# A change to a kernel

A Trainium2 kernel in raw Bass. Each change is traced through the code before it is run; then its result is given, and at the end why.

## The inputs

The reference program's inputs, by name, type and shape:

~~~text
x: float32 [8, 64, 256]
ctx_768: float32 [8, 1024, 192]
L0_xattn_Wq: float32 [256, 256]
L0_xattn_bq: float32 [256]
L0_xattn_Wk: float32 [192, 256]
L0_xattn_bk: float32 [256]
L0_xattn_Wv: float32 [192, 256]
L0_xattn_bv: float32 [256]
L0_attn_Wc_down: float32 [256, 128]
L0_attn_Wq_up: float32 [128, 256]
L0_attn_Wkv_up: float32 [128, 32]
L0_attn_Wc_proj: float32 [256, 256]
L0_ffn_gate_w: float32 [256, 8]
L0_ffn_w1: float32 [8, 256, 1024]
L0_ffn_w2: float32 [8, 1024, 256]
L1_xattn_Wq: float32 [256, 1024]
L1_xattn_Wk: float32 [192, 1024]
L1_xattn_Wv: float32 [192, 1024]
L1_xattn_Wo: float32 [1024, 256]
L1_xattn_bo: float32 [256]
L1_attn_Wq: float32 [256, 256]
L1_attn_bq: float32 [256]
L1_attn_Wk: float32 [256, 256]
L1_attn_bk: float32 [256]
L1_attn_Wv: float32 [256, 256]
L1_attn_bv: float32 [256]
L1_attn_Wr: float32 [256, 512]
L1_attn_br: float32 [512]
L1_attn_Wo: float32 [256, 256]
L1_attn_bo: float32 [256]
L1_ffn_w_router: float32 [256, 16]
L1_ffn_w_fc: float32 [16, 256, 128]
L1_ffn_w_gate: float32 [16, 256, 128]
L1_ffn_w_proj: float32 [16, 128, 256]
L2_xattn_Wq: float32 [256, 1024]
L2_xattn_Wk: float32 [192, 1024]
L2_xattn_Wv: float32 [192, 1024]
L2_xattn_Wo: float32 [1024, 256]
L2_xattn_bo: float32 [256]
L2_attn_Wq: float32 [256, 256]
L2_attn_Wk: float32 [256, 256]
L2_attn_Wv: float32 [256, 256]
L2_attn_Wo: float32 [256, 256]
L2_ffn_waff: float32 [8, 256]
L2_ffn_W1: float32 [8, 256, 1024]
L2_ffn_b1: float32 [8, 1024]
L2_ffn_W2: float32 [8, 1024, 256]
L2_ffn_b2: float32 [8, 256]
L2_ffn_affinity_threshold: float32 []
L3_xattn_ln1_g: float32 [256]
L3_xattn_ln1_b: float32 [256]
L3_xattn_ln2_g: float32 [192]
L3_xattn_ln2_b: float32 [192]
L3_xattn_Wq: float32 [256, 256]
L3_xattn_bq: float32 [256]
L3_xattn_Wk: float32 [192, 256]
L3_xattn_bk: float32 [256]
L3_xattn_Wv: float32 [192, 256]
L3_xattn_bv: float32 [256]
L3_xattn_Wo: float32 [256, 256]
L3_xattn_bo: float32 [256]
L3_attn_W_qkv: float32 [768, 256]
L3_attn_W_out: float32 [256, 256]
L3_ffn_Win: float32 [256, 64]
L3_ffn_bin_: float32 [64]
L3_ffn_W1: float32 [64, 16]
L3_ffn_b1: float32 [64, 16]
L3_ffn_W2: float32 [64, 16]
L3_ffn_b2: float32 [64]
L3_ffn_Wout: float32 [64, 256]
L3_ffn_bout: float32 [256]
~~~

## The kernel

This version passes the check below. Parts that the changes do not touch are left out, as marked.

~~~python
import numpy as np
import concourse.bass as bass
from concourse import mybir
from contextlib import ExitStack
F32 = mybir.dt.float32
BF16 = mybir.dt.bfloat16
F16 = mybir.dt.float16
ALU = mybir.AluOpType
ACT = mybir.ActivationFunctionType
X = mybir.AxisListType.X
B, S, D = 8, 64, 256
LK, DC = 1024, 192
TOK = B * S
NT = TOK // 128
KT = LK // 128
D2 = DC - 128
HB, DHB = 16, 64
NPAIR = HB // 2
# ... lines 19 to 34 stand in the diff
CW = {}
_at = 0
for _name, _width in (
    ("ident", 128), ("ones", 128), ("same", 128), ("tri", 128), ("delta", 64), ("causal", 64),
    ("bcausal", 128), ("bfull", 128), ("before", 64), ("slot32", 32), ("slot16", 16), ("rev8", 8),
    ("rev16", 16), ("nhalf", 64), ("half", 8),
# ... lines 41 to 48 left out
def build(nc, widths, units_d, const_d, ctx_d, x_d, out_d, last_layer):
    ctx = ExitStack()
    with ctx:
        sem = lambda name: ctx.enter_context(nc.semaphore(name))
        consts_loaded, out_stored, x_final, x_loaded = sem("consts_loaded"), sem("out_stored"), sem("x_final"), sem("x_loaded")
        units_used = sem("units_used")
        dve_step, pool_step = sem("dve_step"), sem("pool_step")
        ln_T, ln_rstd, ln_stats, ln_xn = sem("ln_T"), sem("ln_rstd"), sem("ln_stats"), sem("ln_xn")
        ln_xnT_act, ln_xnT_dve = sem("ln_xnT_act"), sem("ln_xnT_dve")
        layer_out = sem("layer_out")
# ... lines 59 to 64 stand in the diff
        na_PTH, na_PTL, na_S = sem("na_PTH"), sem("na_PTL"), sem("na_S")
        na_T, na_Z, na_ZT, na_ZTs = sem("na_T"), sem("na_Z"), sem("na_ZT"), sem("na_ZTs")
        na_Zs, na_kb, na_kbs, na_max = sem("na_Zs"), sem("na_kb"), sem("na_kbs"), sem("na_max")
# ... lines 68 to 96 left out
        slot_loaded = [sem(f"slot{n}_loaded") for n in range(NSLOT)]
        stage_loaded = [sem(f"stage{n}_loaded") for n in range(STAGES)]
        sb = lambda name, shape, dt=F32: ctx.enter_context(nc.sbuf_tensor(name, shape, dt))
        CN = sb("ctx_keys", [128, B * KT, 2 * DC], F16)
        CT = sb("ctx_T", [128, 3, B * LK], F16)
        ident16 = sb("ident16", [128, 128], F16)
        ring = sb("ring", [128, NSLOT, SLOT])
        cst = sb("cst", [128, NCONST])
# ... lines 105 to 111 stand in the diff
        def C(name, rows=slice(0, 128)):
            at, width = CW[name]
            return cst[rows, at:at + width]
        def wv(at, *dims, rows=slice(0, 128)):
            n = int(np.prod(dims))
            assert at + n <= WORK
            ap = wk[rows, at:at + n]
            if len(dims) == 2:
                ap = ap.rearrange("p (a b) -> p a b", b=dims[1])
            if len(dims) == 3:
                ap = ap.rearrange("p (a b c) -> p a b c", b=dims[1], c=dims[2])
            if len(dims) == 4:
                ap = ap.rearrange("p (a b c d) -> p a b c d", b=dims[1], c=dims[2], d=dims[3])
            return ap
        def wh(at, *dims, rows=slice(0, 128)):
            n = int(np.prod(dims))
            assert n % 2 == 0 and at + n // 2 <= WORK
            ap = wk[rows, at:at + n // 2].bitcast(F16)
            if len(dims) == 2:
                ap = ap.rearrange("p (a b) -> p a b", b=dims[1])
            if len(dims) == 3:
                ap = ap.rearrange("p (a b c) -> p a b c", b=dims[1], c=dims[2])
            return ap
        def unit(name, at, *dims, rows=slice(0, 128)):
            n = int(np.prod(dims))
            assert at + n <= widths[name], (name, at, dims)
            ap = ring[rows, UIDX[name] % NSLOT, at:at + n]
            if len(dims) == 2:
                ap = ap.rearrange("p (a b) -> p a b", b=dims[1])
            if len(dims) == 3:
                ap = ap.rearrange("p (a b c) -> p a b c", b=dims[1], c=dims[2])
            return ap
        def bank(n, *dims, rows=slice(0, 128), at=0):
            m = int(np.prod(dims))
            nb = max(1, (at + m + 511) // 512)
            ap = ps[rows, n:n + nb, :].rearrange("p a b -> p (a b)")[:, at:at + m]
            if len(dims) == 2:
                ap = ap.rearrange("p (a b) -> p a b", b=dims[1])
            if len(dims) == 3:
                ap = ap.rearrange("p (a b c) -> p a b c", b=dims[1], c=dims[2])
            if len(dims) == 4:
                ap = ap.rearrange("p (a b c d) -> p a b c d", b=dims[1], c=dims[2], d=dims[3])
            return ap
        def half(par):
            return slice(64 * par, 64 * par + 64)
        def mm(out, lhsT, rhs, start=True, stop=True):
            return PE.matmul(out, lhsT, rhs, start=start, stop=stop)
        ident = C("ident")
        st6 = sb("st6", [128, NT, 6])
# ... lines 161 to 167 stand in the diff
        XAL = wh(8448, 2, 256)
        XZ = wv(8704, 2, DC)
        XZT = wv(9088, 2, 256)
        XNM, XRS, XRI = wv(9600, 4), wv(9604, 4), wv(9608, 4)
        NAH, NAL = wh(0, 2, TOK), wh(512, 2, TOK)
        NCR, ONES16 = wh(8192, TOK, rows=slice(0, 33)), wh(8448, TOK, rows=slice(0, 33))
# ... lines 174 to 236 left out
        AT_Q, AT_A, AT_S = 0, 3, 7
        block = ctx.enter_context(nc.Block())
        @block.sync
        def _(sp):
# ... lines 241 to 243 left out
            def load(n):
                nonlocal at
                name = UNITS[n]
                if n >= NSLOT:
                    sp.wait_ge(units_used, n - NSLOT + 1)
                w = widths[name]
                sp.dma_start(ring[:, n % NSLOT, 0:w], units_d[at:at + 128 * w].rearrange("(p w) -> p w", p=128)) \
                    .then_inc(slot_loaded[n % NSLOT], 16)
# ... lines 252 to 274 left out
        def _(pool):
            pool.wait_ge(consts_loaded, 16)
            def rsqrt(n, src, dst, cols, eps):
                pool.wait_ge(ln_stats, n + 1)
# ... lines 279 to 288 stand in the diff
                if l == 8:
                    pool.wait_ge(L2f_norms2, 2)
                    POOL.tensor_tensor(RA, RA, C("half")[:, 0:NT], ALU.pow).then_inc(L2f_norms, 1)
                    POOL.tensor_tensor(RS1, RS1, C("half")[:, 0:8], ALU.pow).then_inc(L2f_norms, 1)
                    for g in range(NGROUP):
                        pool.wait_ge(cx_stats, g + 1)
                        r = PRS[:, g % 2, :]
                        POOL.tensor_scalar(r, PMV[:, g % 2, :, 1], 1e-5, None, ALU.add).then_inc(pool_step, 1)
                        pool.wait_ge(pool_step, n + g + 1)
                        POOL.tensor_tensor(r, r, C("nhalf")[:, 0:GROUP], ALU.pow).then_inc(cx_rstd, 1)
        @block.scalar
        def _(act):
            act.wait_ge(consts_loaded, 16)
            def layernorm(key, affine=None):
                act.wait_ge(ln_T, LNT[key] + 1)
                if affine is None:
                    ACTE.copy(xnT[:, 0, :], ps[:, 0, :]).then_inc(ln_xnT_act, 1)
                else:
                    g, b = affine
                    ACTE.activation(xnT[:, 0, :], ps[:, 0, :], ACT.Identity, scale=C(g)[:, 0:1],
                                    bias=C(b)[:, 0:1]).then_inc(ln_xnT_act, 1)
            def wide(k):
                for r in range(0, NPAIR, 2):
                    act.wait_ge(xa_q, 8 * k + r + 1)
                    ACTE.mul(XQ[:, r, :], ps[:, r, :], DHB ** -0.5).then_inc(xa_qs, 1)
# ... lines 314 to 331 stand in the diff
                def batch(b, first, last):
                    t0 = 64 * k + 8 * b if isinstance(b, int) else b * 8 + 64 * k
                    for r in range(NPAIR):
# ... lines 335 to 345 stand in the diff
                    batch(b, False, False)
                batch(B - 1, False, True)
                t1 = 64 * (k + 1)
                spread(t1 - 1, 7, False)
                for r in (5, 6, 7):
                    heads(t1 - 8 + r, r, B - 1)
            def split_high(p, g):
# ... lines 353 to 356 left out
                ACTE.copy(CN[:, GROUP * g:GROUP * g + GROUP, 0:DC], stage(p, g)).then_inc(cx_hi, 1)
# ... lines 358 to 362 left out
            def narrow_high(k, parts=range(3)):
                for c in parts:
                    act.wait_ge(na_A, 3 * k + c + 1)
                    if c == 2:
                        ACTE.copy(NCR, bank(2, TOK, rows=slice(0, 33))).then_inc(na_AH, 1)
                    elif k == 0:
                        ACTE.copy(NAH[:, c, :], ps[:, c, :]).then_inc(na_AH, 1)
                    else:
                        ACTE.activation(NAH[:, c, :], ps[:, c, :], ACT.Identity,
                                        scale=C("L3x_g2")[:, c:c + 1]).then_inc(na_AH, 1)
# ... lines 373 to 390 stand in the diff
                    if i >= 1:
                        spread(i - 1)
                spread(NT - 1)
            def self16(k):
                scale = 0.25 if k == 0 else 48 ** -0.5
                for h in range(2):
                    for r in (0, 1, 4, 5):
                        act.wait_ge(sa_q, 8 * k + 4 * h + r // 2 + 1)
                        src = bank(r // 2, 256, at=256 * (r % 2))
                        if k == 0:
                            ACTE.copy(QC[:, r, :], src).then_inc(sa_qs_act, 1)
                        else:
                            ACTE.activation(QC[:, r, :], src, ACT.Identity,
                                            bias=C("L1a_bq")[:, r:r + 1]).then_inc(sa_qs_act, 1)
                    for r in (0, 1, 4, 5):
                        if k == 1:
                            act.wait_ge(sa_k, 4 * h + r // 2 + 1)
                            ACTE.activation(KC[:, r, :], bank(4 + r // 2, 256, at=256 * (r % 2)), ACT.Identity,
                                            bias=C("L1a_bk")[:, r:r + 1]).then_inc(sa_ks_act, 1)
                    for u in range(4):
                        t = 8 * k + 4 * h + u
                        if u >= 1:
                            act.wait_ge(sa_T, t)
                            ACTE.copy(PT[:, (u - 1) % 2, :], ps[:, 2 + (u - 1) % 2, :]).then_inc(sa_PT, 1)
                        act.wait_ge(sa_d, t + 1)
                        ACTE.activation(SC[:, u % 2, :], SC[:, u % 2, :], ACT.Exp, scale=scale).then_inc(sa_exp, 1)
                    act.wait_ge(sa_T, 8 * k + 4 * h + 4)
                    ACTE.copy(PT[:, 1, :], ps[:, 3, :]).then_inc(sa_PT, 1)
                    act.wait_ge(sa_y, 2 * k + h + 1)
                    ACTE.copy(YT[:, 0, 256 * h:256 * h + 256], ps[:, 4, 256 * h:256 * h + 256]).then_inc(sa_ys, 1)
            def self1(k):
                act.wait_ge(s1_q, 1 + k)
                ACTE.copy(SQ, bank(2, 2, TOK)).then_inc(s1_qs, 1)
                act.wait_ge(s1_v, 1 + k)
                ACTE.copy(SV[:, 0:2, :], bank(6, 2, D)).then_inc(s1_vs, 1)
                act.wait_ge(s1_d, 1 + k)
                ACTE.activation(SS, SS, ACT.Exp, scale=D ** -0.5).then_inc(s1_exp, 1)
                act.wait_ge(s1_T, 1 + k)
                ACTE.copy(SPT, bank(1, NT, 128)).then_inc(s1_PT, 1)
# ... lines 430 to 498 left out
            if last_layer > 8:
# ... lines 500 to 510 left out
                for e in range(8):
                    for f in range(8):
# ... lines 513 to 526 left out
                        ACTE.activation(EH[:, n % 4, :], ps[:, 4 + n % 2, :], ACT.Gelu,
                                        bias=C("L2f_b1")[:, n:n + 1]).then_inc(L2f_hs, 1)
# ... lines 529 to 538 left out
            if last_layer > 11:
                layernorm(11)
                act.wait_ge(L3f_ss, 1)
                for h in range(16):
                    if h >= 4:
                        act.wait_ge(L3f_acc, h - 3)
                    ACTE.activation(FT[:, h % 4, :], FS, ACT.Relu, scale=C("L3f_W1")[:, h:h + 1],
                                    bias=C("L3f_b1")[:, h:h + 1]).then_inc(L3f_relu, 1)
        @block.vector
        def _(dve):
            chain = [0]
            def link(ins):
                chain[0] += 1
                ins.then_inc(dve_step, 1)
                dve.wait_ge(dve_step, chain[0])
# ... lines 554 to 556 left out
            def layernorm(key, affine=None):
                n = LN[key]
                src = xn if key == "9b" else x
# ... lines 560 to 566 left out
                for i in range(NT):
                    DVE.tensor_scalar(xn[:, i, :], src[:, i, :], mv[:, i, 0:1], rstd[:, i:i + 1], ALU.subtract,
                                      ALU.mult).then_inc(ln_xn, 1)
# ... lines 570 to 575 left out
                else:
                    g, b = affine
                    DVE.tensor_scalar(xnT[:, 1, :], ps[:, 1, :], C(g)[:, 1:2], C(b)[:, 1:2], ALU.mult,
                                      ALU.add).then_inc(ln_xnT_dve, 1)
# ... lines 580 to 587 left out
            def wide(k):
                for r in range(1, NPAIR, 2):
                    dve.wait_ge(xa_q, 8 * k + r + 1)
                    DVE.tensor_scalar(XQ[:, r, :], ps[:, r, :], DHB ** -0.5, None, ALU.mult).then_inc(xa_qs, 1)
                def rowmax(t, r):
                    dve.wait_ge(xa_S, t + 1)
                    DVE.tensor_reduce(XNM[:, r % 4:r % 4 + 1], bank(2 * (r % 2), 1024), X, ALU.max,
                                      negate=True).then_inc(xa_max, 1)
# ... lines 596 to 630 stand in the diff
                batch(0, True, False)
                with dve.Fori(1, B - 1) as b:
                    batch(b, False, False)
# ... lines 634 to 640 stand in the diff
                ztrans(t1 - 1, 7)
            def context_stats(g):
# ... lines 643 to 655 left out
            def split_low(p, g):
                dve.wait_ge(cx_hi, NGROUP * p + g + 1)
                c = slice(GROUP * g, GROUP * g + GROUP)
                src = stage(p, g)
# ... lines 660 to 666 left out
            def narrow_queries(k, parts=range(2)):
                for c in parts:
# ... lines 669 to 671 left out
                    DVE.tensor_scalar(NQ[:, c, :], ps[:, 2 + c, :], C("L0x_bq" if k == 0 else "L3x_bq")[:, c:c + 1],
                                      D ** -0.5, ALU.add, ALU.mult).then_inc(na_qs, 1)
            def narrow_low(k, parts=range(3)):
                for c in parts:
                    dve.wait_ge(na_AH, 3 * k + c + 1)
                    if c == 2:
                        R = slice(32, 33)
                        DVE.tensor_tensor(NCR[R], bank(2, TOK, rows=R), NCR[R], ALU.subtract).then_inc(na_AL, 1)
                    elif k == 0:
                        DVE.tensor_tensor(NAL[:, c, :], ps[:, c, :], NAH[:, c, :], ALU.subtract).then_inc(na_AL, 1)
                    else:
                        DVE.scalar_tensor_tensor(NAL[:, c, :], ps[:, c, :], C("L3x_g2")[:, c:c + 1], NAH[:, c, :],
                                                 ALU.mult, ALU.subtract).then_inc(na_AL, 1)
            def narrow_max(k, i):
# ... lines 686 to 699 stand in the diff
                    c = slice(128 * i, 128 * i + 128)
                    if k == 0:
                        DVE.tensor_copy(NZT1[:, c], bank(7, 128)).then_inc(na_ZTs, 1)
                        DVE.tensor_copy(NZT2[0:D2, c], bank(7, 128, rows=slice(0, D2), at=128)).then_inc(na_ZTs, 1)
                    else:
                        DVE.tensor_scalar(NZT1[:, c], bank(7, 128), C("L3x_g2")[:, 0:1], C("L3x_b2")[:, 0:1],
                                          ALU.mult, ALU.add).then_inc(na_ZTs, 1)
                        DVE.tensor_scalar(NZT2[0:D2, c], bank(7, 128, rows=slice(0, D2), at=128),
# ... lines 708 to 723 stand in the diff
                        normalise(i - 2)
                spread(NT - 1)
                ztrans(NT - 3)
                normalise(NT - 2)
                ztrans(NT - 2)
                normalise(NT - 1)
                ztrans(NT - 1)
            def self16(k):
                for h in range(2):
                    for r in (2, 3, 6, 7):
                        dve.wait_ge(sa_q, 8 * k + 4 * h + r // 2 + 1)
                        src = bank(r // 2, 256, at=256 * (r % 2))
                        if k == 0:
                            DVE.tensor_copy(QC[:, r, :], src).then_inc(sa_qs_dve, 1)
                        else:
                            DVE.tensor_scalar(QC[:, r, :], src, C("L1a_bq")[:, r:r + 1], None,
                                              ALU.add).then_inc(sa_qs_dve, 1)
# ... lines 741 to 743 left out
                    else:
                        for r in (2, 3, 6, 7):
                            dve.wait_ge(sa_k, 4 * h + r // 2 + 1)
                            DVE.tensor_scalar(KC[:, r, :], bank(4 + r // 2, 256, at=256 * (r % 2)),
                                              C("L1a_bk")[:, r:r + 1], None, ALU.add).then_inc(sa_ks_dve, 1)
# ... lines 749 to 751 left out
                    for b in range(4):
                        for e in range(2):
                            R = half(e)
                            if k == 0:
                                src = bank(6, 4, 16, rows=R)[:, b:b + 1, :].to_broadcast([64, 8, 16])
                            else:
                                src = bank(6 + b // 2, 2, 8, 32, rows=R)[:, b % 2, :, 16 * e:16 * e + 16]
# ... lines 759 to 823 left out
                    link(DVE.tensor_tensor(RE, RE, C("before").unsqueeze(1).to_broadcast([128, 8, 64]), ALU.mult))
# ... lines 825 to 834 left out
            for g in range(NGROUP):
                if 0 <= g - AT_Q - 2 < 2:
                    narrow_queries(0, [g - AT_Q - 2])
                if 0 <= g - AT_A - 2 < 3:
# ... lines 839 to 844 stand in the diff
            spread_low(0, NGROUP - 2)
            spread_low(0, NGROUP - 1)
# ... lines 847 to 853 left out
            if last_layer > 2:
# ... lines 855 to 858 left out
                DVE.tensor_tensor(RP, bank(2, NT, 8), bc8(RA), ALU.subtract).then_inc(router_d, 1)
# ... lines 860 to 1066 left out
        def _(pe):
            def loaded(name):
                n = UIDX[name]
                pe.wait_ge(slot_loaded[n % NSLOT], 16 * (n // NSLOT + 1))
# ... lines 1071 to 1080 left out
            def project_out(l, banks, lhs, rhs, n, bias=None, ones=slice(0, 1), used=1):
                for i in range(NT):
# ... lines 1083 to 1088 left out
                    if i == NT - 1 and used:
                        pe.wait_ge(layer_out, 4 * l + 4)
                        pe.sem_inc(units_used, used)
# ... lines 1092 to 1105 left out
            def wide(k):
                L = "L1x" if k == 0 else "L2x"
                l = 3 if k == 0 else 6
                loaded(f"{L}_q")
                wq = unit(f"{L}_q", 0, 2, 1024)
                for r in range(NPAIR):
                    for c in range(2):
                        ins = mm(ps[:, r, :], wq[:, c, 128 * r:128 * r + 128], xnT[:, c, :], c == 0, c == 1)
                    ins.then_inc(xa_q, 1)
# ... lines 1115 to 1138 stand in the diff
                        kk = bass.ds(b * LK + 512 * n, 512)
                        mm(o, ah[:, 0:128], CT[:, 0, kk], True, False)
                        mm(o, ah[:, 0:128], CT[:, 2, kk], False, False)
                        mm(o, al[:, 0:128], CT[:, 0, kk], False, False)
                        mm(o, ah[:, 128:256], CT[:, 1, kk], False, False)
# ... lines 1144 to 1175 stand in the diff
                    if not first:
                        pe.wait_ge(xa_OT, t)
                    pe.wait_ge(xa_AL, before + 1)
                    for e in range(2):
                        o = bank(7, 64, rows=half(e), at=256)
# ... lines 1181 to 1186 left out
                def batch(b, first, last):
                    t0 = 64 * k + 8 * b if isinstance(b, int) else b * 8 + 64 * k
                    for r in range(NPAIR):
                        t = t0 + r
# ... lines 1191 to 1226 stand in the diff
                loaded(ua)
                for c in parts:
                    for d in range(2):
                        ins = mm(ps[:, 2 + c, :], wq[:, d, 128 * c:128 * c + 128], xnT[:, d, :], d == 0, d == 1)
                    ins.then_inc(na_q, 1)
            def narrow_keys(k, parts=range(3)):
                ua = "L0x_a" if k == 0 else "L3x_a"
                wkt = unit(ua, 512, 2, 256)
                kb = unit(ua, 1024, 2, 33) if k == 0 else NKB
                pe.wait_ge(na_qs, 2 * k + 2)
                for a in parts:
                    if a == 2 and k == 1:
                        pe.wait_ge(na_kbs, 2)
                    for c in range(2):
                        if a < 2:
                            ins = mm(ps[:, a, :], wkt[:, c, 128 * a:128 * a + 128], NQ[:, c, :], c == 0, c == 1)
                        else:
                            ins = mm(bank(2, TOK, rows=slice(0, 33)), kb[:, c, :], NQ[:, c, :], c == 0, c == 1)
                    ins.then_inc(na_A, 1)
            def narrow_scores(k, i, parts=range(4)):
# ... lines 1247 to 1253 stand in the diff
                    q = slice(64 * b, 64 * b + 64)
                    o = ps[half(par), 2 * (i % 2) + n, :]
                    kk = slice(b * LK + 512 * n, b * LK + 512 * n + 512)
# ... lines 1257 to 1262 left out
                    if part == 3:
                        ins.then_inc(na_S, 1)
            def narrow(k):
                ub = "L0x_b" if k == 0 else "L3x_b"
                wvv = unit(ub, 0, 2, D)
# ... lines 1268 to 1299 stand in the diff
                    PE.transpose(bank(7, 128, rows=slice(0, D2), at=128), XZ[:, i % 2, 128:DC], ident) \
                        .then_inc(na_ZT, 1)
                for i in range(NT + 2):
# ... lines 1303 to 1317 left out
                else:
# ... lines 1319 to 1324 left out
                    project_out(9, (2, 3, 4, 5), lambda c, i: NV[:, c, tile(i)], lambda c: wo[:, c, :], 2,
                                bias=unit(ub, 1024, D, rows=slice(0, 1)), used=2)
            def self16(k):
                l = 1 if k == 0 else 4
                for h in range(2):
# ... lines 1330 to 1373 left out
                    def scores(u):
# ... lines 1375 to 1378 left out
                        for par in range(2):
                            c = slice(64 * (2 * ii + par), 64 * (2 * ii + par) + 64)
                            R = slice(64 * j, 64 * j + (16 if k == 0 else 48))
# ... lines 1382 to 1385 left out
                    def attend(u):
                        t = 8 * k + 4 * h + u
                        ii, j = u // 2, u % 2
                        pe.wait_ge(sa_P, t + 1)
                        if u >= 2:
                            pe.wait_ge(sa_PT, t - 1)
                        for m in range(4):
                            ins = PE.transpose(bank(2 + u % 2, 128, at=128 * m), SC[:, u % 2, 128 * m:128 * m + 128],
                                               ident)
                        ins.then_inc(sa_T, 1)
                        pe.wait_ge(sa_PT, t + 1)
                        if u == 0:
                            pe.wait_ge(sa_vs, 2 * k + h + 1)
                        for par in range(2):
                            b = 2 * ii + par
                            for m in range(4):
                                ins = mm(bank(4 + j, 64, rows=slice(32 * m, 32 * m + 32), at=256 * h + 64 * b),
                                         VB[:, b, 4 * j + m, :], PT[:, u % 2, 128 * m + 64 * par:128 * m + 64 * par + 64])
                        if u == 3:
                            ins.then_inc(sa_y, 1)
# ... lines 1406 to 1415 left out
                else:
                    wo = unit("L1a_v", 512, 2, D)
                    project_out(4, (0, 1, 2, 3), lambda c, i: YT[:, c, tile(i)], lambda c: wo[:, c, :], 2,
                                bias=unit("L1a_v", 1280, D, rows=slice(0, 1)), used=3)
            def self1(k):
                L, l = ("L2a", 7) if k == 0 else ("L3a", 10)
# ... lines 1422 to 1455 left out
            for g in range(NGROUP):
# ... lines 1457 to 1461 left out
                if 0 <= g - AT_S < 8:
                    i, part = (g - AT_S) // 4, (g - AT_S) % 4
# ... lines 1464 to 1478 left out
            if last_layer > 2:
# ... lines 1480 to 1526 left out
                for i in range(NT):
                    for e in range(8):
                        R = slice(32 * i, 32 * i + 32)
# ... lines 1530 to 1720 left out
def packed(g):
    u = {}
    cat = lambda *a: np.concatenate(a, axis=1)
    def keys_transposed(wk):
        return chunks(np.concatenate([wk.T, wk.T[:, 128:DC]], axis=1))
# ... lines 1726 to 1742 left out
    u["L0a_b"] = chunks(order(g["L0_attn_Wc_proj"].T).T)
    for e in range(8):
        u[f"L0f_{e}_w1"] = chunks(g["L0_ffn_w1"][e])
        u[f"L0f_{e}_w2"] = chunks(g["L0_ffn_w2"][e])
        u[f"L2f_{e}_w1"] = chunks(g["L2_ffn_W1"][e])
# ... lines 1748 to 1761 stand in the diff
    def qr(q, r):
        p = np.zeros((q.shape[0], 16, 64), np.float32)
        p[:, :, 0:16] = q.reshape(-1, 16, 16)
        p[:, :, 16:48] = r.reshape(-1, 16, 32)
        return p.reshape(q.shape[0], 1024)
# ... lines 1767 to 1789 left out
    par, t = p // 64, p % 64
    same = par[:, None] == par[None, :]
# ... lines 1792 to 1851 left out
~~~

## The check

Each version is built for the chip and then run in the instruction-level simulator with its race detector on. The run must end, and the outputs must be finite and agree with the reference within bounds. A version can fail by a data race, a semaphore race, a deadlock, NaN or inf, wrong values, a read of memory that it has not written, or a refusal by the build. The simulator fills memory that was never written with NaN and refuses most reads of bytes that still belong to an earlier tile.

## Change 1, to the kernel above

~~~diff
--- before.py
+++ after.py
@@ -19,16 +19,16 @@
 LAYERS = 12
 CAP = 512
 SLOT = 2048
-NSLOT = 7
+NSLOT = 6
 GROUP = 4
 NGROUP = B * KT // GROUP
 STAGES = 6
 FIRST_STAGE_SLOT = NSLOT - STAGES // 2
 UNITS = ["L0x_a", "L0x_b", "L0a_a", "L0a_b"]
 UNITS += [f"L0f_{e}_{w}" for e in range(8) for w in ("w1", "w2")]
-UNITS += ["L1x_q", "L1x_k0", "L1x_k1", "L1x_v", "L1x_o", "L1a_q", "L1a_k", "L1a_v"]
+UNITS += ["L1x_q", "L1x_k", "L1x_v", "L1x_o", "L1a_q", "L1a_k", "L1a_v"]
 UNITS += [f"L1f_g{g}" for g in range(4)] + [f"L1f_p{g}" for g in range(2)]
-UNITS += ["L2x_q", "L2x_k0", "L2x_k1", "L2x_v", "L2x_o", "L2a", "L2f_b2"]
+UNITS += ["L2x_q", "L2x_k", "L2x_v", "L2x_o", "L2a", "L2f_b2"]
 UNITS += [f"L2f_{e}_{w}" for e in range(8) for w in ("w1", "w2")]
 UNITS += ["L3x_a", "L3x_b", "L3a", "L3f"]
 UIDX = {u: n for n, u in enumerate(UNITS)}
@@ -59,6 +59,7 @@
         xa_A, xa_AH, xa_AL, xa_O, xa_OT = sem("xa_A"), sem("xa_AH"), sem("xa_AL"), sem("xa_O"), sem("xa_OT")
         xa_P, xa_PTH, xa_PTL, xa_S = sem("xa_P"), sem("xa_PTH"), sem("xa_PTL"), sem("xa_S")
         xa_T, xa_Z, xa_ZT, xa_ZTs = sem("xa_T"), sem("xa_Z"), sem("xa_ZT"), sem("xa_ZTs")
+        xa_B, xa_PL, na_PL = sem("xa_B"), sem("xa_PL"), sem("na_PL")
         xa_Zs, xa_max, xa_q, xa_qs = sem("xa_Zs"), sem("xa_max"), sem("xa_q"), sem("xa_qs")
         xa_recip = sem("xa_recip")
         na_A, na_AH, na_AL, na_P = sem("na_A"), sem("na_AH"), sem("na_AL"), sem("na_P")
@@ -105,7 +106,7 @@
         x = sb("x", [128, NT, D])
         xn = sb("xn", [128, NT, D])
         xnT = sb("xnT", [128, 2, TOK])
-        WORK = 9800
+        WORK = 11080
         wk = sb("wk", [128, WORK])
         ps = ctx.enter_context(nc.psum_tensor("ps", [128, 8, 512], F32))
         PE, DVE, ACTE, POOL = nc.tensor, nc.vector, nc.scalar, nc.gpsimd
@@ -161,7 +162,10 @@
         mv = sb("mv", [128, NT, 2])
         rstd = sb("rstd", [128, 2 * NT])
         XQ = wv(0, NPAIR, TOK)
-        XP = wv(4096, 2, 1024)
+        XP = wv(4096, 1024)
+        PL = wh(5120, 2, 1024)
+        PH = wh(9800, 2, 1024)
+        XB = wv(10824, 2, 128)
         PTH = wh(6144, 2, KT, 128)
         PTL = wh(7168, 2, KT, 128)
         XAH = wh(8192, 2, 256)
@@ -279,10 +283,25 @@
                 POOL.tensor_scalar(dst, src, float(eps), None, ALU.add).then_inc(pool_step, 1)
                 pool.wait_ge(pool_step, n + 1 if n <= 8 else n + 1 + NGROUP)
                 POOL.tensor_tensor(dst, dst, C("nhalf")[:, 0:cols], ALU.pow).then_inc(ln_rstd, 1)
+            def block_diagonal(k):
+                pool.wait_ge(xa_qs, 8 * k + 8)
+                def batch(b, first):
+                    t0 = 64 * k + 8 * b if first else b * 8 + 64 * k
+                    for r in range(NPAIR):
+                        if not (first and r < 2):
+                            pool.wait_ge(xa_A, t0 + r - 1)
+                        POOL.tensor_tensor(XB[:, r % 2, :].rearrange("p (a b) -> p a b", b=64),
+                                           XQ[:, r, bass.ds(b * 64, 64)].unsqueeze(1).to_broadcast([128, 2, 64]),
+                                           C("same").rearrange("p (a b) -> p a b", b=64), ALU.mult).then_inc(xa_B, 1)
+                batch(0, True)
+                with pool.Fori(1, B) as b:
+                    batch(b, False)
             n = 0
             for l in range(last_layer):
                 rsqrt(n, mv[:, :, 1], rstd[:, 0:NT], NT, 1e-5)
                 n += 1
+                if l in (3, 6):
+                    block_diagonal(l // 3 - 1)
                 if l == 9:
                     rsqrt(n, mv[:, :, 1], rstd[:, 0:NT], NT, 1e-5)
                     n += 1
@@ -314,18 +333,22 @@
                 def queries(t, r):
                     act.wait_ge(xa_A, t + 1)
                     ACTE.copy(XAH[:, r % 2, :], bank(7, 256)).then_inc(xa_AH, 1)
-                def exp(t, r, first):
+                def exp(t, r, first, second):
                     act.wait_ge(xa_max, t + 1)
+                    m = XNM[:, r % 4:r % 4 + 1]
                     if not first:
-                        act.wait_ge(xa_T, 2 * t - 2)
-                    ACTE.activation(XP[:, r % 2, :], bank(2 * (r % 2), 1024), ACT.Exp, bias=XNM[:, r % 4:r % 4 + 1],
+                        act.wait_ge(xa_PL, t)
+                    ACTE.activation(XP, bank(2 * (r % 2), 1024), ACT.Exp, bias=m,
                                     accum_out=XRS[:, r % 4:r % 4 + 1]).then_inc(xa_P, 1)
+                    if not (first or second):
+                        act.wait_ge(xa_T, 2 * t - 3)
+                    ACTE.activation(PH[:, r % 2, :], bank(2 * (r % 2), 1024), ACT.Exp, bias=m).then_inc(xa_P, 1)
                 def spread(t, r, first):
                     if not first:
                         act.wait_ge(xa_Z, t - 1)
-                    for g in range(2):
-                        act.wait_ge(xa_T, 2 * t + g + 1)
-                        ACTE.copy(PTH[:, r % 2, 4 * g:4 * g + 4, :], bank(4 + g, 4, 128)).then_inc(xa_PTH, 1)
+                    act.wait_ge(xa_T, 2 * t + 1)
+                    ACTE.copy(PTH[:, r % 2, :, :], bank(4, 512).bitcast(F16).rearrange("p (a b) -> p a b", b=128)) \
+                        .then_inc(xa_PTH, 1)
                 def heads(t, r, b):
                     act.wait_ge(xa_O, t + 1)
                     ACTE.copy(XQ[:, r, bass.ds(b * 64, 64)], bank(7, 64, at=256)).then_inc(xa_OT, 1)
@@ -335,11 +358,11 @@
                         t = t0 + r
                         if not (last and r == NPAIR - 1):
                             queries(t + 1, r + 1)
+                        exp(t, r, first and r == 0, first and r == 1)
                         if not (first and r < 1):
                             spread(t - 1, (r - 1) % NPAIR, first and r < 3)
                         if not (first and r < 3):
                             heads(t - 3, (r - 3) % NPAIR, b if r >= 3 else b - 1)
-                        exp(t, r, first and r < 2)
                 queries(64 * k, 0)
                 batch(0, True, False)
                 with act.Fori(1, B - 1) as b:
@@ -373,18 +396,22 @@
             def narrow_exp(k, i):
                 t = 4 * k + i
                 act.wait_ge(na_max, t + 1)
+                if i >= 1:
+                    act.wait_ge(na_PL, t)
+                ACTE.activation(XP, bank(2 * (i % 2), 1024), ACT.Exp, bias=XNM[:, i:i + 1],
+                                accum_out=XRS[:, i:i + 1]).then_inc(na_P, 1)
                 if i >= 2:
-                    act.wait_ge(na_T, 2 * t - 2)
-                ACTE.activation(XP[:, i % 2, :], bank(2 * (i % 2), 1024), ACT.Exp, bias=XNM[:, i:i + 1],
-                                accum_out=XRS[:, i:i + 1]).then_inc(na_P, 1)
+                    act.wait_ge(na_T, 2 * t - 3)
+                ACTE.activation(PH[:, i % 2, :], bank(2 * (i % 2), 1024), ACT.Exp,
+                                bias=XNM[:, i:i + 1]).then_inc(na_P, 1)
             def narrow(k):
                 def spread(i):
                     t = 4 * k + i
                     if i >= 2:
                         act.wait_ge(na_Z, t - 1)
-                    for g in range(2):
-                        act.wait_ge(na_T, 2 * t + g + 1)
-                        ACTE.copy(PTH[:, i % 2, 4 * g:4 * g + 4, :], bank(4 + g, 4, 128)).then_inc(na_PTH, 1)
+                    act.wait_ge(na_T, 2 * t + 1)
+                    ACTE.copy(PTH[:, i % 2, :, :], bank(4, 512).bitcast(F16).rearrange("p (a b) -> p a b", b=128)) \
+                        .then_inc(na_PTH, 1)
                 for i in range(NT):
                     if k == 1 or i >= 2:
                         narrow_exp(k, i)
@@ -596,35 +623,46 @@
                 def queries(t, r):
                     dve.wait_ge(xa_AH, t + 1)
                     DVE.tensor_tensor(XAL[:, r % 2, :], bank(7, 256), XAH[:, r % 2, :], ALU.subtract).then_inc(xa_AL, 1)
-                def spread(t, r):
-                    for g in range(2):
-                        dve.wait_ge(xa_PTH, 2 * t + g + 1)
-                        c = slice(4 * g, 4 * g + 4)
-                        DVE.tensor_tensor(PTL[:, r % 2, c, :], bank(4 + g, 4, 128), PTH[:, r % 2, c, :],
-                                          ALU.subtract).then_inc(xa_PTL, 1)
+                def split(t, r, first):
+                    dve.wait_ge(xa_P, 2 * t + 2)
+                    if not first:
+                        dve.wait_ge(xa_T, 2 * t - 2)
+                    DVE.tensor_tensor(PL[:, r % 2, :], XP, PH[:, r % 2, :], ALU.subtract).then_inc(xa_PL, 1)
+                def spread(t, r, first):
+                    if not first:
+                        dve.wait_ge(xa_Z, t - 1)
+                    dve.wait_ge(xa_T, 2 * t + 2)
+                    DVE.tensor_copy(PTL[:, r % 2, :, :], bank(5, 512).bitcast(F16).rearrange("p (a b) -> p a b", b=128)) \
+                        .then_inc(xa_PTL, 1)
                 def normalise(t, r):
-                    dve.wait_ge(xa_P, t + 1)
-                    DVE.reciprocal(XRI[:, r % 4:r % 4 + 1], XRS[:, r % 4:r % 4 + 1]).then_inc(xa_recip, 1)
-                    dve.wait_ge(xa_recip, t + 1)
+                    dve.wait_ge(xa_P, 2 * t + 2)
+                    recip = XRI[:, r % 4:r % 4 + 1]
+                    DVE.reciprocal(recip, XRS[:, r % 4:r % 4 + 1]).then_inc(xa_recip, 1)
+                    dve.wait_ge(xa_recip, 2 * t + 1)
                     dve.wait_ge(xa_Z, t + 1)
-                    DVE.tensor_scalar(XZ[:, r % 2, :], bank(6, DC), XRI[:, r % 4:r % 4 + 1], None,
-                                      ALU.mult).then_inc(xa_Zs, 1)
+                    DVE.tensor_scalar(XZ[:, r % 2, :], bank(6, DC), recip, None, ALU.mult).then_inc(xa_recip, 1)
+                    dve.wait_ge(xa_recip, 2 * t + 2)
+                    for c, at in ((slice(128, DC), DC), (slice(0, 128), 256)):
+                        z = XZ[:, r % 2, c]
+                        DVE.scalar_tensor_tensor(z, bank(6, c.stop - c.start, at=at), recip, z, ALU.mult,
+                                                 ALU.add).then_inc(xa_Zs, 1)
                 def ztrans(t, r):
                     dve.wait_ge(xa_ZT, t + 1)
-                    DVE.tensor_copy(XZT[:, r % 2, 0:128], bank(6, 128, at=DC)).then_inc(xa_ZTs, 1)
-                    DVE.tensor_copy(XZT[0:D2, r % 2, 128:256], bank(6, 128, rows=slice(0, D2), at=DC + 128)) \
+                    DVE.tensor_copy(XZT[:, r % 2, 0:128], bank(6, 128)).then_inc(xa_ZTs, 1)
+                    DVE.tensor_copy(XZT[0:D2, r % 2, 128:256], bank(6, 128, rows=slice(0, D2), at=128)) \
                         .then_inc(xa_ZTs, 1)
                 def batch(b, first, last):
                     t0 = 64 * k + 8 * b if isinstance(b, int) else b * 8 + 64 * k
                     for r in range(NPAIR):
                         t = t0 + r
+                        rowmax(t, r)
                         if not (first and r < 3):
                             ztrans(t - 3, (r - 3) % NPAIR)
                         if not (last and r == NPAIR - 1):
                             queries(t + 1, r + 1)
-                        rowmax(t, r)
                         if not (first and r < 1):
-                            spread(t - 1, (r - 1) % NPAIR)
+                            spread(t - 1, (r - 1) % NPAIR, first and r < 3)
+                        split(t, r, first and r < 2)
                         if not (first and r < 2):
                             normalise(t - 2, (r - 2) % NPAIR)
                 queries(64 * k, 0)
@@ -634,7 +672,7 @@
                 batch(B - 1, False, True)
                 t1 = 64 * (k + 1)
                 ztrans(t1 - 3, 5)
-                spread(t1 - 1, 7)
+                spread(t1 - 1, 7, False)
                 normalise(t1 - 2, 6)
                 ztrans(t1 - 2, 6)
                 normalise(t1 - 1, 7)
@@ -686,14 +724,25 @@
                 dve.wait_ge(na_S, 4 * k + i + 1)
                 DVE.tensor_reduce(XNM[:, i:i + 1], bank(2 * (i % 2), 1024), X, ALU.max, negate=True) \
                     .then_inc(na_max, 1)
+            def narrow_split(k, i):
+                t = 4 * k + i
+                dve.wait_ge(na_P, 2 * t + 2)
+                if i >= 2:
+                    dve.wait_ge(na_T, 2 * t - 2)
+                DVE.tensor_tensor(PL[:, i % 2, :], XP, PH[:, i % 2, :], ALU.subtract).then_inc(na_PL, 1)
             def narrow(k):
                 DVE.memset(NZT2[D2:D2 + 1], 1.0).then_inc(na_ones, 1)
                 def normalise(i):
                     t = 4 * k + i
-                    dve.wait_ge(na_P, t + 1)
-                    link(DVE.reciprocal(XRI[:, i:i + 1], XRS[:, i:i + 1]))
+                    dve.wait_ge(na_P, 2 * t + 2)
+                    recip = XRI[:, i:i + 1]
+                    link(DVE.reciprocal(recip, XRS[:, i:i + 1]))
                     dve.wait_ge(na_Z, t + 1)
-                    DVE.tensor_scalar(XZ[:, i % 2, :], bank(6, DC), XRI[:, i:i + 1], None, ALU.mult).then_inc(na_Zs, 1)
+                    link(DVE.tensor_scalar(XZ[:, i % 2, :], bank(6, DC), recip, None, ALU.mult))
+                    for c, at in ((slice(128, DC), DC), (slice(0, 128), 256)):
+                        z = XZ[:, i % 2, c]
+                        DVE.scalar_tensor_tensor(z, bank(6, c.stop - c.start, at=at), recip, z, ALU.mult,
+                                                 ALU.add).then_inc(na_Zs, 1)
                 def ztrans(i):
                     t = 4 * k + i
                     dve.wait_ge(na_ZT, t + 1)
@@ -708,16 +757,19 @@
                                           C("L3x_g2")[0:D2, 1:2], C("L3x_b2")[0:D2, 1:2],
                                           ALU.mult, ALU.add).then_inc(na_ZTs, 1)
                 def spread(i):
-                    for g in range(2):
-                        dve.wait_ge(na_PTH, 2 * (4 * k + i) + g + 1)
-                        c = slice(4 * g, 4 * g + 4)
-                        DVE.tensor_tensor(PTL[:, i % 2, c, :], bank(4 + g, 4, 128), PTH[:, i % 2, c, :],
-                                          ALU.subtract).then_inc(na_PTL, 1)
+                    t = 4 * k + i
+                    if i >= 2:
+                        dve.wait_ge(na_Z, t - 1)
+                    dve.wait_ge(na_T, 2 * t + 2)
+                    DVE.tensor_copy(PTL[:, i % 2, :, :], bank(5, 512).bitcast(F16).rearrange("p (a b) -> p a b", b=128)) \
+                        .then_inc(na_PTL, 1)
                 for i in range(NT):
                     if k == 1 or i >= 2:
                         narrow_max(k, i)
                     if i >= 1:
                         spread(i - 1)
+                    if k == 1 or i >= 1:
+                        narrow_split(k, i)
                     if i >= 3:
                         ztrans(i - 3)
                     if i >= 2:
@@ -839,6 +891,8 @@
                     narrow_low(0, [g - AT_A - 2])
                 if g == AT_S + 5:
                     narrow_max(0, 0)
+                if g == AT_S + 7:
+                    narrow_split(0, 0)
                 split_low(0, g)
                 if g >= 2:
                     spread_low(0, g - 2)
@@ -1115,24 +1169,21 @@
                 pe.wait_ge(xa_q, 8 * k + 8)
                 release(1)
                 pe.wait_ge(xa_qs, 8 * k + 8)
-                loaded(f"{L}_k0")
-                loaded(f"{L}_k1")
+                loaded(f"{L}_k")
                 loaded(f"{L}_v")
-                wkt = [unit(f"{L}_k{h}", 0, 4, 2, 256) for h in range(2)]
+                wkt = unit(f"{L}_k", 0, NPAIR, 256)
                 wvv = unit(f"{L}_v", 0, 2, 1024)
-                def queries(b, t, r, first):
+                def queries(t, r, first):
+                    pe.wait_ge(xa_B, t + 1)
                     if not first:
                         pe.wait_ge(xa_OT, t - 4)
-                    for e in range(2):
-                        wkr = wkt[r // 4][:, r % 4, e, :]
-                        rhs = XQ[:, r, bass.ds(b * 64, 64)]
-                        for c in range(2):
-                            ins = mm(bank(7, 64, at=128 * c + 64 * e), wkr[:, 128 * c:128 * c + 128], rhs)
+                    for c in range(2):
+                        ins = mm(bank(7, 128, at=128 * c), wkt[:, r, 128 * c:128 * c + 128], XB[:, r % 2, :])
                     ins.then_inc(xa_A, 1)
                 def scores(b, t, r, first):
                     pe.wait_ge(xa_AL, t + 1)
                     if not first:
-                        pe.wait_ge(xa_P, t - 1)
+                        pe.wait_ge(xa_P, 2 * t - 2)
                     ah, al = XAH[:, r % 2, :], XAL[:, r % 2, :]
                     for n in range(2):
                         o = ps[:, 2 * (r % 2) + n, :]
@@ -1144,32 +1195,28 @@
                         ins = mm(o, al[:, 128:256], CT[:, 1, kk], False, True)
                     ins.then_inc(xa_S, 1)
                 def transposes(t, r, first):
-                    pe.wait_ge(xa_P, t + 1)
-                    for g in range(2):
+                    pe.wait_ge(xa_PL, t + 1)
+                    for g, src, copied in ((0, PH, xa_PTH), (1, PL, xa_PTL)):
                         if not first:
-                            pe.wait_ge(xa_PTL, 2 * t - 1 + g)
-                        for m in range(4):
-                            n = 4 * g + m
-                            ins = PE.transpose(bank(4 + g, 128, at=128 * m), XP[:, r % 2, 128 * n:128 * n + 128], ident)
+                            pe.wait_ge(copied, t)
+                        for n in range(KT):
+                            m = slice(128 * n, 128 * n + 128)
+                            ins = PE.transpose(bank(4 + g, 512).bitcast(F16)[:, m], src[:, r % 2, m], ident16[:, :])
                         ins.then_inc(xa_T, 1)
                 def attend(b, t, r, first):
-                    pe.wait_ge(xa_PTL, 2 * t + 2)
+                    pe.wait_ge(xa_PTH, t + 1)
+                    pe.wait_ge(xa_PTL, t + 1)
                     if not first:
-                        pe.wait_ge(xa_Zs, t)
+                        pe.wait_ge(xa_ZTs, 2 * t)
                     for n in range(KT):
                         part = lambda a, z: CN[:, bass.ds(b * KT + n, 1), a:z].rearrange("p a d -> p (a d)")
-                        ph, pl = PTH[:, r % 2, n, :], PTL[:, r % 2, n, :]
-                        mm(bank(6, DC), ph, part(0, DC), n == 0, False)
-                        mm(bank(6, D2, at=128), ph, part(DC, DC + D2), False, False)
-                        mm(bank(6, 128), ph, part(DC + D2, 2 * DC), False, False)
-                        ins = mm(bank(6, DC), pl, part(0, DC), False, n == KT - 1)
+                        mm(bank(6, 2 * DC), PTH[:, r % 2, n, :], part(0, 2 * DC), n == 0, False)
+                        ins = mm(bank(6, DC), PTL[:, r % 2, n, :], part(0, DC), False, n == KT - 1)
                     ins.then_inc(xa_Z, 1)
-                def ztrans(t, r, first):
-                    pe.wait_ge(xa_Zs, t + 1)
-                    if not first:
-                        pe.wait_ge(xa_ZTs, 2 * t)
-                    PE.transpose(bank(6, 128, at=DC), XZ[:, r % 2, 0:128], ident)
-                    PE.transpose(bank(6, 128, rows=slice(0, D2), at=DC + 128), XZ[:, r % 2, 128:DC], ident) \
+                def ztrans(t, r):
+                    pe.wait_ge(xa_Zs, 2 * t + 2)
+                    PE.transpose(bank(6, 128), XZ[:, r % 2, 0:128], ident)
+                    PE.transpose(bank(6, 128, rows=slice(0, D2), at=128), XZ[:, r % 2, 128:DC], ident) \
                         .then_inc(xa_ZT, 1)
                 def heads(t, r, before, first=False):
                     pe.wait_ge(xa_ZTs, 2 * t + 2)
@@ -1191,36 +1238,36 @@
                         end = last and r == NPAIR - 1
                         scores(b, t, r, first and r < 2)
                         if not end:
-                            queries(b if r < NPAIR - 1 else b + 1, t + 1, (r + 1) % NPAIR, first and r < 4)
+                            queries(t + 1, (r + 1) % NPAIR, first and r < 4)
                         if not (first and r < 3):
-                            ztrans(t - 3, (r - 3) % NPAIR, first and r == 3)
+                            ztrans(t - 3, (r - 3) % NPAIR)
                         if not (first and r < 1):
                             transposes(t - 1, (r - 1) % NPAIR, first and r == 1)
+                        if not (first and r < 2):
+                            attend(b if r >= 2 else b - 1, t - 2, (r - 2) % NPAIR, first and r == 2)
                         if not (first and r < 3):
                             heads(t - 3, (r - 3) % NPAIR, t if end else t + 1, first and r == 3)
-                        if not (first and r < 2):
-                            attend(b if r >= 2 else b - 1, t - 2, (r - 2) % NPAIR, first and r == 2)
-                queries(0, 64 * k, 0, True)
+                queries(64 * k, 0, True)
                 batch(0, True, False)
                 with pe.Fori(1, B - 1) as b:
                     batch(b, False, False)
                 batch(B - 1, False, True)
                 t1 = 64 * (k + 1)
-                ztrans(t1 - 3, 5, False)
+                ztrans(t1 - 3, 5)
                 transposes(t1 - 1, 7, False)
+                attend(B - 1, t1 - 2, 6, False)
                 heads(t1 - 3, 5, t1 - 1)
-                attend(B - 1, t1 - 2, 6, False)
-                ztrans(t1 - 2, 6, False)
+                ztrans(t1 - 2, 6)
+                attend(B - 1, t1 - 1, 7, False)
                 heads(t1 - 2, 6, t1 - 1)
-                attend(B - 1, t1 - 1, 7, False)
-                ztrans(t1 - 1, 7, False)
+                ztrans(t1 - 1, 7)
                 heads(t1 - 1, 7, t1 - 1)
                 loaded(f"{L}_o")
                 pe.wait_ge(xa_OT, t1)
                 wo = unit(f"{L}_o", 0, 8, D)
                 project_out(l, (0, 1, 2, 3), lambda c, i: XQ[:, c, tile(i)], lambda c: wo[:, c, :], 8,
                             bias=wvv[D2:D2 + 1, 1, 0:D],
-                            ones=slice(D2, D2 + 1), used=4)
+                            ones=slice(D2, D2 + 1), used=3)
             def narrow_queries(k, parts=range(2)):
                 ua = "L0x_a" if k == 0 else "L3x_a"
                 wq = unit(ua, 0, 2, D)
@@ -1247,7 +1294,7 @@
                 pe.wait_ge(na_AL, 3 * k + 3)
                 t = 4 * k + i
                 if i >= 2:
-                    pe.wait_ge(na_P, t - 1)
+                    pe.wait_ge(na_P, 2 * t - 2)
                 for part in parts:
                     par, n = part // 2, part % 2
                     b = 2 * i + par
@@ -1268,32 +1315,31 @@
                 R = slice(0, D2 + 1)
                 def transposes(i):
                     t = 4 * k + i
-                    pe.wait_ge(na_P, t + 1)
-                    for g in range(2):
+                    pe.wait_ge(na_PL, t + 1)
+                    for g, src, copied in ((0, PH, na_PTH), (1, PL, na_PTL)):
                         if i >= 1:
-                            pe.wait_ge(na_PTL, 2 * t - 1 + g)
-                        for m in range(4):
-                            n = 4 * g + m
-                            ins = PE.transpose(bank(4 + g, 128, at=128 * m), XP[:, i % 2, 128 * n:128 * n + 128], ident)
+                            pe.wait_ge(copied, t)
+                        for n in range(KT):
+                            m = slice(128 * n, 128 * n + 128)
+                            ins = PE.transpose(bank(4 + g, 512).bitcast(F16)[:, m], src[:, i % 2, m], ident16[:, :])
                         ins.then_inc(na_T, 1)
                 def attend(i):
                     t = 4 * k + i
-                    pe.wait_ge(na_PTL, 2 * t + 2)
+                    pe.wait_ge(na_PTH, t + 1)
+                    pe.wait_ge(na_PTL, t + 1)
                     if i >= 1:
-                        pe.wait_ge(na_Zs, t)
+                        pe.wait_ge(na_Zs, 2 * t)
                     for par in range(2):
-                        o = bank(6, DC, rows=half(par))
+                        o = bank(6, 2 * DC, rows=half(par))
                         for n in range(KT):
                             kt = (2 * i + par) * KT + n
                             ph, pl = (a[:, i % 2, n, 64 * par:64 * par + 64] for a in (PTH, PTL))
-                            mm(o, ph, CN[:, kt, 0:DC], n == 0, False)
-                            mm(o[:, 128:DC], ph, CN[:, kt, DC:DC + D2], False, False)
-                            mm(o[:, 0:128], ph, CN[:, kt, DC + D2:], False, False)
-                            ins = mm(o, pl, CN[:, kt, 0:DC], False, n == KT - 1)
+                            mm(o, ph, CN[:, kt, :], n == 0, False)
+                            ins = mm(o[:, 0:DC], pl, CN[:, kt, 0:DC], False, n == KT - 1)
                     ins.then_inc(na_Z, 1)
                 def ztrans(i):
                     t = 4 * k + i
-                    pe.wait_ge(na_Zs, t + 1)
+                    pe.wait_ge(na_Zs, 2 * t + 2)
                     if i >= 1:
                         pe.wait_ge(na_ZTs, 2 * t)
                     PE.transpose(bank(7, 128), XZ[:, i % 2, 0:128], ident)
@@ -1748,14 +1794,7 @@
         u[f"L2f_{e}_w2"] = chunks(g["L2_ffn_W2"][e])
     for L, n in (("L1x", "L1_xattn"), ("L2x", "L2_xattn")):
         u[f"{L}_q"] = chunks(g[n + "_Wq"])
-        p = np.zeros((8, 2, 2, 64, 256), np.float32)
-        wk = g[n + "_Wk"].T
-        wk = np.concatenate([wk, wk[:, 128:DC]], axis=1).reshape(8, 2, 64, 256)
-        for e in range(2):
-            p[:, e, e] = wk[:, e]
-        p = p.reshape(8, 2, 128, 256).transpose(2, 0, 1, 3)
-        u[f"{L}_k0"] = p[:, 0:4].reshape(128, -1)
-        u[f"{L}_k1"] = p[:, 4:8].reshape(128, -1)
+        u[f"{L}_k"] = keys_transposed(g[n + "_Wk"])
         u[f"{L}_v"] = chunks(g[n + "_Wv"])
         u[f"{L}_v"][D2, 1024:1024 + D] = g[n + "_bo"]
         u[f"{L}_o"] = chunks(g[n + "_Wo"])
~~~

### Trace

1. Hunks in order.
- Constants: `NSLOT` 7→6, so `FIRST_STAGE_SLOT` 4→3; `L1x_k0/k1` and `L2x_k0/k1` merge into one `_k` unit each.
- Semaphores `xa_B`, `xa_PL`, `na_PL` are added.
- `WORK` 9800→11080. `XP` becomes single, and `PL`, `PH` (fp16, two slots each) and `XB` are new.
- Pool: `block_diagonal` writes `XB`.
- ACT wide and narrow: two exps per tile (`XP`, `PH`), and one PTH copy from bank 4.
- DVE wide and narrow: `split`, a PTL copy from bank 5, and a three-part `normalise`. The context loop gains `narrow_split(0, 0)` at g=14.
- PE: `queries` from `XB`, fp16 transposes into banks 4 and 5, a 384-column attend in bank 6, ztrans in bank 6 columns 0–255, and `used=3`.
- Host: `L1x_k` and `L2x_k` come from `keys_transposed`.

2. Space and layout. The ring loses 2048·4 = 8192 bytes per partition and the work area gains 1280·4 = 5120, so the total falls. XP is words 4096–5119, PL 5120–6143, PTH from 6144, PH 9800–10823, XB 10824–11079. The old two-slot XP covered 4096–6143, and the old `WORK` ended at 9800, so nothing older lies under PH or XB. What else may occupy 5120–5631 at g=14 is in lines left out.

3. Weights. `keys_transposed` concatenates [1024,192] and [1024,64] into [1024,256]; chunked, that is 8·256 = 2048 words, exactly `SLOT`. `unit(.., 0, NPAIR, 256)` matches. Partition p of chunk r is head p//64 of pair r.

4. Is `XB` the right right-hand side? `XB[p, a, j] = XQ[p, r, 64b+j] * same[p, 64a+j]` is nonzero only for a = p//64. The product lands at 128c+64a in bank 7, the old 128c+64e place. Pool touches only SBUF, all fp32, each partition its own, so the cross-core hazard does not arise.

5. XB ordering. Pool waits `xa_qs` 8k+8 before reading XQ. For t=2 it waits `xa_A` ≥ 1, meaning queries 0 has left slot 0; for t=8 it waits 7, for t=63 it waits 62. PE waits `xa_B` t+1; 8 + 7·8 = 64 increments per k serve t=0..63, and k=1 starts at 65. Could ACT `heads` overwrite XQ of pair t before Pool reads it? `heads(t)` follows queries t, which followed `xa_B`. For k=1, t=64 and 65 have no slot wait, but `xa_qs` 16 follows PE's projections, which come after its k=0 queries. Pool's `pool_step` numbering is untouched.

6. Exp and XP. `exp(t)` waits `xa_PL` ≥ t, so split t-1 has read XP. For PH it waits `xa_T` ≥ 2t-3: at t=2 that is 1, the g=0 transposes of tile 0. Split t-2 also read PH, covered by `xa_PL` ≥ t. The first two tiles skip only the `xa_T` wait. `split(t)` waits `xa_P` 2t+2 and `xa_T` 2t-2; at t=2 that is 2, the g=1 transposes of tile 0, the last reader of PL slot 0. `scores(t)` waits `xa_P` 2t-2, both exps of t-2, before rewriting that bank pair. XNM slot t%4 is rewritten by rowmax t, after DVE passed split t-1.

7. Banks 4 and 5. Eight 128-column fp16 transposes fill 2 KiB, one bank. The Trainium skill's PSUM page says a 2-byte transpose writes word pairs and places each element correctly for even, aligned unit-step runs; these are such. Input, identity and output are all fp16. Bank 4 is rewritten after `xa_PTH` ≥ t, bank 5 after `xa_PTL` ≥ t. ACT reads only bank 4 and DVE only bank 5. PTH and PTL slots wait `xa_Z` ≥ t-1. DVE formerly inherited this through ACT's `xa_PTH`; it now has its own wait. Attend now waits both copies.

8. Bank 6, the riskiest aliasing: ztrans now overwrites Z. PE `ztrans(t)` waits `xa_Zs` 2t+2, both final adds of t, which read columns 192–255 and 256–383. `attend(t)` waits `xa_ZTs` 2t, both copies of ztrans t-1. For t=1 that is 2. The start matmul then covers all 384 columns, so later matmuls accumulate correctly. The last `stop` matmul covers only columns 0–191; the same page says `last_mm` acts like 0x0, so values in 192–383 are complete once `xa_Z` fires.

9. Arithmetic. CN columns 192–255 are low parts of channels 128–191, and 256–383 those of 0–127. The pairs `(slice(128, DC), DC)` and `(slice(0, 128), 256)` match. `xa_recip` runs 2t+1 for the reciprocal and 2t+2 for the scaling, each waited before its same-engine reader. Each `scalar_tensor_tensor` has one PSUM tensor input. In narrow, `link` supplies those waits.

10. Does the reordered wide loop deadlock? Iteration t on PE: scores t, queries t+1, ztrans t-3, transposes t-1, attend t-2, heads t-3. Attend t-2 needs DVE ztrans t-3, preceded in its iteration only by rowmax t, which needs scores t. Transposes t-1 needs split t-1, from DVE's previous iteration. ACT exp t needs rowmax t and split t-1; DVE spread t-1 needs transposes t-1; split t needs exp t, which precedes ACT's spread. Heads t-3 needs `xa_AL` t+2 from DVE queries t+1, placed before DVE's spread. No cycle. Tail: attend 63 needs `xa_ZTs` 126, from DVE ztrans 62, placed before normalise 63.

11. Bank 7. Queries t+1 waits `xa_OT` t-3, the copy of heads t-4; heads t-3 waits `xa_AL` t+2. ACT, DVE and PE accesses stay apart despite the move of heads.

12. Narrow. `narrow_exp(i)` waits `na_PL` t, PH waits `na_T` 2t-3, attend waits `na_Zs` 2t, ztrans 2t+2. k=0: split 0 is in the context loop, splits 1–3 in `narrow`: four in total, so k=1 starts at 5. ACT's call for tiles 0 and 1 of k=0 is in lines left out; g=14 follows the max at g=12.

13. Ring. `release(1)` plus `used=3` equals q, k, v, o. Stage slots are now 3–5; `L3x_a` (55) is in slot 1 and `L3x_b` (56) in slot 2, but `L3a` (57) now falls in slot 3, a stage slot. The sync lines for the context loads are left out, so this stays open.

14. Weighing. No printed line yields a fault. The riskiest new access is ztrans over Z in bank 6, closed by `pe.wait_ge(xa_Zs, 2 * t + 2)` and `pe.wait_ge(xa_ZTs, 2 * t)`. The remaining doubt is unseen ring staging and unseen work-area aliases. The version is expected to pass.

Verdict before the run: it passes the check (chance of passing: 77 in 100).

### Result

The version passed the check.

## Why change 1 passed

A near version failed with a data race:

~~~text
RaceCondition: Serialization hazard (Pool instruction with Q7 core 0 writing SBUF partitions 64-79 then Pool instruction with Q7 core 4 writing SBUF partitions 64-79): the earlier instruction is Pool instruction #8 and engine Pool is only synchronized with Pool instructions through #4 when the current instruction issues; two Q7 cores both reading, or both writing, the same 16 SBUF partitions at the same time can corrupt data and hang the Pool engine (seen on trn2 hardware). Make the Pool engine wait for the earlier instruction's completion before it issues the current one.
Earlier instruction:
I-233 :  PL Memset out=[dt.float32@wk_set+720072:[[11080, 64], [1, 128]]] mode=Const constant=0 
[cut]
~~~

From that version to this one:

~~~diff
--- before.py
+++ after.py
@@ -284,7 +284,4 @@
                 pool.wait_ge(pool_step, n + 1 if n <= 8 else n + 1 + NGROUP)
                 POOL.tensor_tensor(dst, dst, C("nhalf")[:, 0:cols], ALU.pow).then_inc(ln_rstd, 1)
-            for e in range(2):
-                for i in range(2):
-                    POOL.memset(XB[half(e), i, :], 0.0)
             def block_diagonal(k):
                 pool.wait_ge(xa_qs, 8 * k + 8)
@@ -294,7 +291,7 @@
                         if not (first and r < 2):
                             pool.wait_ge(xa_A, t0 + r - 1)
-                        for e in range(2):
-                            POOL.tensor_copy(XB[half(e), r % 2, 64 * e:64 * e + 64],
-                                             XQ[half(e), r, bass.ds(b * 64, 64)]).then_inc(xa_B, 1)
+                        POOL.tensor_tensor(XB[:, r % 2, :].rearrange("p (a b) -> p a b", b=64),
+                                           XQ[:, r, bass.ds(b * 64, 64)].unsqueeze(1).to_broadcast([128, 2, 64]),
+                                           C("same").rearrange("p (a b) -> p a b", b=64), ALU.mult).then_inc(xa_B, 1)
                 batch(0, True)
                 with pool.Fori(1, B) as b:
@@ -1178,5 +1175,5 @@
                 wvv = unit(f"{L}_v", 0, 2, 1024)
                 def queries(t, r, first):
-                    pe.wait_ge(xa_B, 2 * t + 2)
+                    pe.wait_ge(xa_B, t + 1)
                     if not first:
                         pe.wait_ge(xa_OT, t - 4)
~~~

The easiest place to break was the filling of `XB` on Pool, a queue with no barrier between its Q7 cores. Both halves are written by one `POOL.tensor_tensor` over all 128 partitions, with `C("same")` supplying the zeros. Every printed Pool compute operand starts at partition 0, so a given 16-partition group stays with the same core from one instruction to the next.

The near version cleared `XB[half(e), i, :]` with memsets. For e = 1 the operand starts at partition 64, and the cores are counted from that start, so core 0 writes 64-79. In a 128-partition instruction starting at 0, core 4 writes them. The message names exactly this: a 64-partition `Memset` as Pool instruction #8, with Pool synchronized only through #4. The later instruction is cut off; it is likely the first `rsqrt` add into `rstd`, which waits on `ln_stats` and not on the memsets. The per-half `tensor_copy` calls had the same changing start; that they would fail too was not run.

The deciding rule is the message's: two cores writing the same 16 partitions need a wait for completion between them. The Trainium skill's GPSIMD page supports its basis: consecutive Pool instructions are no barrier between cores. Reuse of an `XB` slot is held by `pool.wait_ge(xa_A, t0 + r - 1)`, and its readers by `pe.wait_ge(xa_B, t + 1)`.

On a chip. No chip run of this version is shown, and a pass in the simulator leaves that open.

The trace in hindsight. The forecast was right. Step 4 touched the deciding place with "each partition its own, so the cross-core hazard does not arise", but did not compare start partitions with the neighbouring Pool instructions, so its reason is incomplete. Steps 5 and 8 closed the slot reuse and bank 6.

Step 6 is false in "The first two tiles skip only the `xa_T` wait": tile 0 of each k also skips `act.wait_ge(xa_PL, t)`, since its `first` is true.

Steps 2, 12 and 13 left aliases, the early exp calls and ring staging to omitted lines. The pass settles these doubts for the simulator check only.

To carry over. When Pool instructions are added on a partition slice, compare each operand's start partition with those of neighbouring Pool instructions, and look for a completion wait wherever the same partitions pass to a different Q7 core.
